# A change to a kernel

A Trainium2 kernel in raw Bass for eight cores. Each change is traced through the code before it is run; then its result is given, and at the end why.

## The inputs

From the reference program:

~~~python
kernel_name = 'mk_xattn_ffn_d2_seqx_r8_2c94a7'
~~~

The reference program's inputs, by name, type and shape, before any split over the cores:

~~~text
x: float32 [32, 128, 128]
ctx_1024: float32 [32, 128, 128]
L0_xattn_Wq: float32 [128, 128]
L0_xattn_bq: float32 [128]
L0_xattn_Wk: float32 [128, 128]
L0_xattn_bk: float32 [128]
L0_xattn_Wv: float32 [128, 128]
L0_xattn_bv: float32 [128]
L0_xattn_Wo: float32 [128, 128]
L0_xattn_bo: float32 [128]
L0_ffn_clip_x: float32 [1]
L0_ffn_clip_down: float32 [1]
L0_ffn_w_gate: float32 [352, 128]
L0_ffn_w_up: float32 [352, 128]
L0_ffn_w_down: float32 [128, 352]
L1_xattn_Wq: float32 [128, 128]
L1_xattn_Wk: float32 [128, 128]
L1_xattn_Wv: float32 [128, 128]
L1_xattn_bv: float32 [128]
L1_xattn_Wo: float32 [128, 128]
L1_xattn_bo: float32 [128]
L1_ffn_gate_w: float32 [16, 128]
L1_ffn_expert_bias: float32 [16]
L1_ffn_w1: float32 [16, 128, 128]
L1_ffn_w2: float32 [16, 128, 128]
L1_ffn_w3: float32 [16, 128, 128]
L1_ffn_sw1: float32 [128, 128]
L1_ffn_sw2: float32 [128, 128]
L1_ffn_sw3: float32 [128, 128]
~~~

## The kernel

This version passes the check below. Parts that the changes do not touch are left out, as marked.

~~~python
from contextlib import ExitStack, contextmanager
import concourse.bass as bass
from concourse import mybir
F32 = mybir.dt.float32
F16 = mybir.dt.float16
BF16 = mybir.dt.bfloat16
ALU = mybir.AluOpType
ACT = mybir.ActivationFunctionType
AX = mybir.AxisListType
P = 128
B = 32
S = 128
D = 128
# ... lines 14 to 17 left out
CB = 4
CT = CB * S
# ... lines 20 to 22 left out
OB = B // CORES
# ... lines 24 to 27 left out
E = 16
# ... lines 29 to 42 left out
LOSCALE = 2048.0
# ... lines 44 to 51 left out
def build(nc, x, ctxT, w, consts, outT):
    ds = bass.ds
    with ExitStack() as top:
        def sb(name, shape, dt=F32):
            return top.enter_context(nc.sbuf_tensor(name, shape, dt))
        def sem(name):
            return top.enter_context(nc.semaphore(name))
        X = sb("X", [P, B, D])
# ... lines 60 to 68 left out
        identf = packed[:, 0:P]
# ... lines 70 to 78 left out
        onesf = sb("onesf", [P, P])
# ... lines 80 to 82 left out
        HL = sb("HL", [P, 2, 4, CT], F16)
        KD = sb("KD", [P, 2, HG, CT], F16)
        QDW = sb("QDW", [P, 2, NG * HG * CT // 2])
        QD = [QDW[:, u, :].bitcast(F16).rearrange("p (g h t) -> p g h t", g=NG, h=HG) for u in range(2)]
        KPB = sb("KPB", [P, 2, NG, CT], F16)
        KP = [KPB[:, u] for u in range(2)]
        VR = sb("VR", [P, 3, CB, H, VS])
        HOWN = sb("HOWN", [P, NI, CT])
# ... lines 91 to 100 stand in the diff
            nc.vector.tensor_copy(MEAN[:, :], moments[:, b:b + CB, 0])
            nc.vector.tensor_scalar(VAR[:, :], moments[:, b:b + CB, 1], EPS, None, ALU.add).then_inc(step, 1)
            dve.wait_ge(step, 2)
            nc.vector.tensor_tensor(NWS[:, :], RSTD[:, :], RSTD[:, :], ALU.mult).then_inc(step, 1)
            dve.wait_ge(step, 3)
            nc.vector.scalar_tensor_tensor(NWS[:, :], NWS[:, :], -0.5, VAR[:, :], ALU.mult, ALU.mult).then_inc(step, 1)
            dve.wait_ge(step, 4)
            nc.vector.scalar_tensor_tensor(RSTD[:, :], NWS[:, :], 1.5, RSTD[:, :], ALU.add, ALU.mult).then_inc(step, 1)
# ... lines 109 to 118 left out
        def q_stores(scratch, u):
            rows = scratch.rearrange("(m n d) t -> m d n t", n=3, d=DK)
            return [(rows[:, :, n, :], HL[:, u, part, :]) for n, part in ((0, q_hi), (1, q_hi), (2, q_lo))]
# ... lines 122 to 130 left out
        WARM_START, WARM_FILL, WARM_FFN, WARM_DOWN, WARM_L1, WARM_MOE = 10, 3, 5, 7, 9, 5
        WARM_AFTER_DOWN, WARM_STEP = 11, 1
        def layer(L):
            t = f"L{L}"
# ... lines 135 to 141 stand in the diff
            else:
                PIECES = []
            order = {(c, p): n for n, (_, c, p) in enumerate(PIECES)}
            at_step = {}
# ... lines 146 to 149 left out
            START = -12 if first else 0
            HALVES = [slice(n * CT // 2, (n + 1) * CT // 2) for n in range(2)]
            stats_step = {}
            for b in range(nb if first else 0):
# ... lines 154 to 161 stand in the diff
                    return bank[6]
                return bank[(0, 1, 6, 5)[p]] if first and c == 0 else bank[5]
            def q_slot(c):
                return c % 2
            def v_slot(c):
                return c % RING_V if first else V_SLOT1
            with ExitStack() as own:
                def osb(name, shape, dt=F32):
                    return own.enter_context(nc.sbuf_tensor(f"{name}{L}", shape, dt))
                XN = osb("XN", [P, 2, CB, D])
                XNT = osb("XNT", [P, 2, CT])
                PT = osb("PT", [P, 2, NG, HG * S])
                OT = osb("OT", [P, 2, 2 * S])
                M = osb("M", [P, 2, H])
                MT = osb("MT", [H, 2, S], F16)
                REC = osb("REC", [P, 2, H])
# ... lines 178 to 190 left out
                piece_mm, kept, low = (sem(f"{n}_{t}") for n in ("piece_mm", "piece_kept", "low_made"))
                stored_q = [sem(f"q_stored{u}_{t}") for u in range(2)]
                prob_in = [sem(f"probs_operands_loaded{u}_{t}") for u in range(2)]
                s_mm, maxed = sem(f"scores_ready_{t}"), sem(f"maxima_taken_{t}")
# ... lines 195 to 202 left out
                root = sem(f"own_root_{t}")
                NPROB = (1 if first else 0) + HG
                def wait(eng, semaphore, value):
                    if value > 0:
# ... lines 207 to 214 stand in the diff
                        def load_ctx(c):
                            if c >= 2:
                                sp.wait_ge(piece_mm, order[c - 2, V_PIECE] + 1)
                            col = c % NC
                            sp.dma_start(CX[:, c % 2, :], ctxT[:, col * CT:(col + 1) * CT]).then_inc(cx_in[c % 2], 16)
                        def store(c, piece, stores, done):
                            if first:
                                sp.wait_ge(kept, order[c, piece] + 1)
                            else:
                                sp.wait_ge(kept, 4)
                            for n, (dst, src) in enumerate(stores):
                                if n == len(stores) - 1:
                                    if first:
                                        sp.wait_ge(low, low_order[c, piece] + 1)
                                    else:
                                        sp.wait_ge(low, 2)
# ... lines 231 to 290 left out
                    def _(pool):
                        count = [0]
                        def link(ins):
                            count[0] += 1
                            ins.then_inc(pstep, 1)
                            pool.wait_ge(pstep, count[0])
                        def normalise(which, moments, aggregated, c, out, done):
                            b = slice(c * CB, (c + 1) * CB)
                            full = [P, CB, D]
# ... lines 300 to 310 left out
                            nc.gpsimd.tensor_tensor(out, out, r.unsqueeze(2).to_broadcast(full), ALU.mult).then_inc(done, 1)
                        def normalise_in(c):
                            if c >= 2:
                                pool.wait_ge(piece_mm, order[c - 2, XT_PIECE] + 1)
# ... lines 315 to 318 left out
                        def add_bias(c):
# ... lines 320 to 323 left out
                            nc.gpsimd.tensor_tensor(xs, xs, BO[:, L, :].unsqueeze(1).to_broadcast([P, CB, D]),
                                                    ALU.add).then_inc(biased, 1)
                        def split_weights(n):
# ... lines 327 to 331 left out
                            nc.gpsimd.tensor_tensor(lo, w_raw[:, :], hi, ALU.subtract).then_inc(w_split, 1)
                        def load_weights(n):
# ... lines 334 to 337 left out
                            pool.dma_start(raw[:, 0:E, :], w[a]).then_inc(w_in, 16)
                            pool.dma_start(raw[:, E, :], w[b]).then_inc(w_in, 16)
# ... lines 340 to 361 left out
                    def _(pe):
                        def piece(c, p):
# ... lines 364 to 366 left out
                            if not first or n >= 4 and (c, p) != (1, V_PIECE):
                                wait(pe, kept, n)
                                wait(pe, low, sum(order[cp] < n for cp in LOWS))
                            if first and (c, p) == (1, V_PIECE):
                                pe.wait_ge(kept, order[0, XT_PIECE] + 1)
                            if p == XT_PIECE:
                                for j in range(CB):
                                    pe.wait_ge(xn0, c + 1 if first else j + 1)
                                    ins = nc.tensor.transpose(out[:, j * S:(j + 1) * S], XN[:, u, j, :], identf)
# ... lines 376 to 379 left out
                            if p == V_PIECE:
                                for j in range(CB):
                                    ins = nc.tensor.matmul(out[:, j * D:(j + 1) * D], CX[:, u, j * S:(j + 1) * S],
                                                           WV[:, weights, :], start=True, stop=True)
                            if p == Q_PIECE:
                                pe.wait_ge(kept, order[c, XT_PIECE] + 1)
                                ins = nc.tensor.matmul(out[:, :], WQ[:, weights, :], XNT[:, u, :], start=True, stop=True)
                            ins.then_inc(piece_mm, 1)
                        def scores(b, half):
# ... lines 389 to 398 stand in the diff
                            if first and half == 0 and b % CB == 0:
                                pe.wait_ge(kept, order[c, Q_PIECE] + 1)
                                pe.wait_ge(spread, c + 1)
                            if not first and half == 0 and b % 2 == 0:
                                pe.wait_ge(kept, 2 + b // 2 + 1)
                            for k in range(2):
                                rows = slice(R * (2 * half + k), R * (2 * half + k + 1))
                                ins = nc.tensor.matmul(bank[at + k], HL[rows, u, q_hi, tok], KD[rows, u, :, tok],
                                                       start=first, stop=True, tile_position=(rows.start, 0))
                            ins.then_inc(s_mm, 1)
                        def scores_T(b, g):
# ... lines 410 to 416 stand in the diff
                            if g == 0:
                                if b % CB == 0:
                                    pe.wait_ge(prob_in[u], 16 * NPROB * (c // 2 + 1))
# ... lines 420 to 422 left out
                        def turn_maxima(b):
                            pe.wait_ge(maxed, 2 * b + 2)
                            wait(pe, m_kept, b)
                            wait(pe, normed, b - TL)
                            if first and b == 0:
                                pe.wait_ge(kept, order[1, V_PIECE] + 1)
                            nc.tensor.transpose(bank[6][0:H, 0:S], M[:, b % 2, :], identf).then_inc(m_turned, 1)
                        def product_v(b):
                            if b == 0:
                                pe.wait_ge(otz, 1)
                            wait(pe, ot_kept, b)
                            for half in range(2):
                                pe.wait_ge(exped, b * NG + 2 * half + 2)
# ... lines 436 to 445 left out
                        def turn_out(b):
                            pe.wait_ge(ot_kept, b + 1)
                            wait(pe, m_kept, min(b + TL + 1, nb))
                            wait(pe, normed, b)
# ... lines 450 to 453 left out
                        def turn_normed(b):
                            pe.wait_ge(normed, b + 1)
                            wait(pe, added, b)
                            if first and b == 0:
                                pe.wait_ge(biases_made, 1)
                            nc.tensor.transpose(bank[7][:, 0:S], OQ[:, b % 2, :], identf).then_inc(of_turned, 1)
# ... lines 460 to 474 left out
                        else:
                            warm(WARM_L1)
                            for n, half in enumerate(HALVES):
                                for j in (2 * n, 2 * n + 1):
                                    pe.wait_ge(xn0, j + 1)
                                    ins = nc.tensor.transpose(bank[5 + n][:, j % 2 * S:(j % 2 + 1) * S], XN[:, 0, j, :], identf)
                                ins.then_inc(piece_mm, 1)
                                warm(WARM_STEP)
                            for n, half in enumerate(HALVES):
                                pe.wait_ge(kept, n + 1)
                                nc.tensor.matmul(bank[4 + n][:, 0:CT // 2], WQ[:, 1, :], XNT[:, 0, half],
                                                 start=True, stop=True).then_inc(piece_mm, 1)
                        for s in range(START, LAST):
                            t_, o = s - TL, s - TL - 1
                            if alive(s):
# ... lines 490 to 496 stand in the diff
                            if alive(o - 2):
# ... lines 498 to 504 stand in the diff
                            if alive(s):
                                scores(s, 1)
                            if alive(t_):
# ... lines 508 to 515 stand in the diff
                                pe.wait_ge(maxed, 2 * nb)
                                pe.wait_ge(kept, len(PIECES))
                                pe.wait_ge(low, len(LOWS))
                                ffn_weights_tensor(pe)
                            if first and s == 2:
                                turn_biases()
                            if alive(t_):
                                scores_T(t_, 3)
                            if alive(o - 1):
                                turn_normed(o - 1)
                            if alive(o):
                                turn_out(o)
                    @block.scalar
                    def _(act):
                        def keep_piece(c, p):
                            u = q_slot(c)
                            weights = 1 if not first or c == chunks else 0
                            act.wait_ge(piece_mm, order[c, p] + 1)
# ... lines 534 to 556 left out
                        def probs(b, g):
                            act.wait_ge(st_mm, b * NG + g + 1)
                            wait(act, pv, 2 * (b - 2) + g // 2 + 1)
                            nc.scalar.activation(PT[:, b % 2, g, :], bank[2 + g % 2], ACT.Exp, scale=SCALE).then_inc(exped, 1)
                        def keep_maxima(b):
                            act.wait_ge(m_turned, b + 1)
                            wait(act, m_in[b % 2], 16 * (b // 2))
                            nc.scalar.mul(MT[:, b % 2, :], bank[6][0:H, 0:S], -1.0 / MSCALE).then_inc(m_kept, 1)
                        def keep_out_T(b):
                            act.wait_ge(pv, 2 * b + 2)
                            wait(act, turned, b - 1)
                            nc.scalar.copy(OT[:, b % 2, :], bank[4][:, 0:2 * S]).then_inc(ot_kept, 1)
                        def keep_out_F(b):
                            act.wait_ge(of_turned, b + 1)
                            wait(act, proj, b - 1)
                            nc.scalar.copy(OF[:, b % 2, :], bank[7][:, 0:S]).then_inc(of_kept, 1)
                        if first:
# ... lines 574 to 578 left out
                            nc.scalar.activation(SIG[:, 0:1], onesf[:, 0:1], ACT.Exp)
                        else:
                            for n, half in enumerate(HALVES):
                                act.wait_ge(piece_mm, n + 1)
                                nc.scalar.copy(XNT[:, 0, half], bank[5 + n][:, 0:CT // 2]).then_inc(kept, 1)
                            for n, half in enumerate(HALVES):
                                act.wait_ge(piece_mm, 2 + n + 1)
                                nc.scalar.activation(HL[:, 0, q_hi, half], bank[4 + n][:, 0:CT // 2], ACT.Identity,
                                                     bias=bqk[:, 1, 0:1]).then_inc(kept, 1)
                        for s in range(START, LAST):
                            t_, o = s - TL, s - TL - 1
                            if first and s == -5:
                                nc.scalar.activation(QDW[:, 0, :], onesf[:, 0:1].to_broadcast([P, NG * HG * CT // 2]),
                                                     ACT.Copy, scale=0.0).then_inc(zeroed[0], 1)
# ... lines 593 to 606 stand in the diff
                                act.wait_ge(biases_mm, 1)
# ... lines 608 to 617 stand in the diff
                    def _(dve):
                        def stats_in(b):
                            if b % CB == 0:
                                dve.wait_ge(x_in[b // CB], 16)
                            nc.vector.bn_stats(STATS[:, 0, b, :], X[:, b, :]).then_inc(st0, 1)
# ... lines 623 to 625 left out
                        def make_low(c, p):
# ... lines 627 to 629 left out
                            dve.wait_ge(kept, order[c, p] + 1)
                            nc.vector.scalar_tensor_tensor(HL[:, u, part + 1, :], piece_bank(c, p), bqk[:, weights, bias:bias + 1],
                                                           HL[:, u, part, :], ALU.add, ALU.subtract).then_inc(low, 1)
                        def spread_k(c):
                            u = q_slot(c)
                            dve.wait_ge(kept, order[c, K_PIECE] + 1)
# ... lines 636 to 641 left out
                        def normalise(b):
                            dve.wait_ge(turned, b + 1)
                            wait(dve, of_turned, b - 1)
                            out = bank[6][:, 0:2 * S].rearrange("p (h v) -> p h v", v=HV)
                            nc.vector.reciprocal(REC[:, b % 2, :].unsqueeze(2), out[:, :, DK:DK + 1]).then_inc(recd, 1)
                            dve.wait_ge(recd, b + 1)
                            nc.vector.tensor_tensor(OQ[:, b % 2, :].rearrange("p (h d) -> p h d", d=DK), out[:, :, 0:DK],
                                                    REC[:, b % 2, :].unsqueeze(2).to_broadcast([P, H, DK]),
                                                    ALU.mult).then_inc(normed, 1)
                        def maxima(b, half):
                            if half == 0:
                                wait(dve, m_turned, b - 1)
                            dve.wait_ge(s_mm, 2 * b + half + 1)
                            at = 512 * max_bank(b, half)
                            nc.vector.tensor_reduce(M[:, b % 2, 2 * HG * half:2 * HG * (half + 1)],
                                                    PS[:, at:at + 1024].rearrange("p (h t) -> p h t", t=S),
                                                    AX.X, ALU.max).then_inc(maxed, 1)
                        def residual(b):
# ... lines 660 to 662 left out
                            nc.vector.tensor_tensor(X[:, b, :], bank[7][:, S:S + D], X[:, b, :], ALU.add).then_inc(added, 1)
                        def stats_out(b):
                            dve.wait_ge(added, b + 1)
                            nc.vector.bn_stats(STATS[:, 1, b, :], X[:, b, :]).then_inc(st1, 1)
# ... lines 667 to 675 left out
                        def normalise_own():
                            chunk_root(dve, MV0, 0, root)
                            for b in range(OB):
                                ins = nc.vector.tensor_scalar(XN[:, 0, b, :], X[:, b, :], MEAN[:, b:b + 1],
                                                              RSTD[:, b:b + 1], ALU.subtract, ALU.mult)
# ... lines 681 to 684 left out
                        else:
                            normalise_own()
                            for n, half in enumerate(HALVES):
                                dve.wait_ge(kept, 2 + n + 1)
                                nc.vector.scalar_tensor_tensor(HL[:, 0, q_lo, half], bank[4 + n][:, 0:CT // 2], bqk[:, 1, 0:1],
                                                               HL[:, 0, q_hi, half], ALU.add, ALU.subtract).then_inc(low, 1)
                        for s in range(START, LAST):
# ... lines 692 to 699 stand in the diff
                            if alive(s):
                                maxima(s, 0)
                            if alive(o - 2):
                                residual(o - 2)
                            for b in stats_step.get(s, []):
                                stats_in(b)
                            if alive(o - 2):
                                stats_out(o - 2)
                            if alive(s):
# ... lines 709 to 714 left out
                            if alive(o - 2):
# ... lines 716 to 728 left out
                        if first:
# ... lines 730 to 735 left out
                            dve.wait_ge(agg1, nb)
# ... lines 737 to 777 left out
        def prepare_vector(dve):
# ... lines 779 to 781 left out
            nc.vector.memset(onesf[:, :], 1.0).then_inc(const_made, 1)
# ... lines 783 to 788 left out
        def warm(matmuls):
            for _ in range(matmuls):
                nc.tensor.matmul(bank[7][:, 3 * P:4 * P], onesf[:, :], onesf[:, :], start=True, stop=True)
# ... lines 792 to 808 left out
        def ffn_weights_vector(dve):
            count = [0]
            def link(ins):
                count[0] += 1
                ins.then_inc(chain, 1)
# ... lines 814 to 827 left out
            def round_tiles(k):
                def stage():
                    linked()
                    for m in range(k * NI, (k + 1) * NI):
                        rows = WR[0:ROWS[m % NI], m, :]
                        ins = nc.vector.tensor_scalar(rows, rows, ISW[0:ROWS[m % NI], m:m + 1], MAGIC, ALU.mult, ALU.add)
                    link(ins)
                return stage
            def round_down():
                link(nc.vector.tensor_scalar(WDR[:, :], WDR[:, :], ISW[:, 2 * NI:], MAGIC, ALU.mult, ALU.add))
            def clip_tiles():
                linked()
                nc.vector.tensor_scalar(WR[:, :, :], WR[:, :, :], MAGIC, QMAX, ALU.subtract, ALU.min).then_inc(quantised, 1)
            def clip_down():
                nc.vector.tensor_scalar(WDR[:, :], WDR[:, :], MAGIC, QMAX, ALU.subtract, ALU.min).then_inc(quantised, 1)
# ... lines 843 to 856 stand in the diff
                link(nc.vector.tensor_scalar(SIG[:, :], SIG[:, :], 1.0, None, ALU.add))
            def sigmoid():
                linked()
                link(nc.vector.reciprocal(SIG[:, :], SIG[:, :]))
            return [largest, largest_down, scales, inverses, round_tiles(0), round_tiles(1), round_down, clip_tiles,
                    clip_down, diagonal, select_columns, select(0), select(1), sigmoid_sum, sigmoid]
        def ffn_weights_tensor(pe):
            pe.wait_ge(quantised, 2)
            for k in range(2):
                for i, rows in enumerate(ROWS):
                    nc.tensor.transpose(bank[k][:, P * i:P * i + rows], WR[0:rows, NI * k + i, :], identf[0:rows, 0:rows])
            for i, rows in enumerate(ROWS):
                out = bank[i][:, INNER:INNER + D] if i < NI - 1 else bank[5][0:rows, 0:D]
                nc.tensor.transpose(out, WDR[:, P * i:P * i + rows], identf)
            pe.wait_ge(sd_made, 1)
            nc.tensor.matmul(bank[5][:, D:2 * D], onesf[:, :], sd_diag[:, :], start=True, stop=True).then_inc(w_turned, 1)
# ... lines 873 to 879 left out
        def ffn():
# ... lines 881 to 884 left out
            with ExitStack() as own:
                def osb(name, shape, dt=F32):
                    return own.enter_context(nc.sbuf_tensor(name, shape, dt))
# ... lines 888 to 904 left out
                maxed = sem("hidden_maxed")
# ... lines 906 to 927 left out
                with nc.Block() as block:
                    @block.vector
                    def _(dve):
                        count = [0]
                        def link(ins):
                            count[0] += 1
                            ins.then_inc(step, 1)
                            dve.wait_ge(step, count[0])
# ... lines 936 to 943 left out
                        def product(n, i):
# ... lines 945 to 947 left out
                            nc.vector.tensor_tensor(hidden_of(n)[:, i, :], up_bank[m % RING], SL[:, m % RING, :],
                                                    ALU.mult).then_inc(hid, 1)
# ... lines 950 to 953 left out
                        def last_maximum(n):
                            dve.wait_ge(hid_last, n + 1)
                            rows = ROWS[LAST_TILE]
                            nc.vector.tensor_reduce(CM[0:rows, LAST_TILE:, n], hidden_of(n)[0:rows, LAST_TILE:, :], AX.X,
                                                    ALU.max, apply_absolute_value=True).then_inc(maxed, 1)
                        nc.vector.tensor_reduce(AMX[:, 0, 0:1], CMX[:, :], AX.X, ALU.max).then_inc(x_max, 1)
# ... lines 960 to 963 left out
                        nc.vector.tensor_scalar(SWX[:, :], SW[:, 0:2 * NI], SACT[:, 0:1], None, ALU.mult).then_inc(x_scale, 1)
# ... lines 965 to 974 left out
                        dve.wait_ge(maxed, NC)
                        link(nc.vector.tensor_reduce(CMS[:, :], CM[:, :, :], AX.X, ALU.max))
                        link(nc.vector.tensor_tensor(CMS[:, :], CMS[:, :], SWX[:, NI:], ALU.mult))
                        nc.vector.tensor_reduce(AMX[:, 1, 0:1], CMS[:, :], AX.X, ALU.max).then_inc(h_max, 1)
# ... lines 979 to 989 left out
                        nc.vector.tensor_scalar(HQ[:, 0, :], own, MAGIC, None, ALU.subtract).then_inc(h_first, 1)
# ... lines 991 to 1003 left out
                    def _(pool):
# ... lines 1005 to 1009 left out
                        def product(n):
                            m = n * NI + LAST_TILE
                            pool.wait_ge(up_kept, n + 1)
                            if n >= OWN + 2:
                                pool.wait_ge(maxed, n - 1)
                            rows = ROWS[LAST_TILE]
                            nc.gpsimd.tensor_tensor(hidden_of(n)[0:rows, LAST_TILE, :], UL[0:rows, n % 2, :],
                                                    SL[0:rows, m % RING, :], ALU.mult).then_inc(hid_last, 1)
# ... lines 1018 to 1021 left out
                        nc.gpsimd.tensor_scalar(last, last, RS[0:rows, LAST_TILE:], MAGIC, ALU.mult,
                                                ALU.add).then_inc(h_last, 1)
# ... lines 1024 to 1027 left out
                        nc.gpsimd.tensor_scalar(HQ[0:rows, LAST_TILE, :], last, MAGIC, None,
                                                ALU.subtract).then_inc(h_last, 1)
                    @block.tensor
                    def _(pe):
                        def whole_amax(which, part, whole):
                            pe.wait_ge(part, 1)
                            nc.tensor.transpose(amax_bank[0:1, 0:P], AMX[:, which, 0:1], identf).then_inc(amax_row, 1)
# ... lines 1035 to 1047 left out
                        def gate_up(*which):
                            def stage(n):
                                for i in which:
                                    m, rows = n * NI + i, ROWS[i]
                                    if i == 0:
                                        pe.wait_ge(xq, n + 1)
                                    if m >= 2:
                                        pe.wait_ge(silu, m - 1)
                                    nc.tensor.matmul(bank[m % 2][0:rows, :], WGT[:, 0, P * i:P * i + rows], XQ[:, n % 2, :],
                                                     start=True, stop=True).then_inc(gate_mm, 1)
                                    up_read(pe, m - RING)
                                    nc.tensor.matmul(up_bank[m % RING][0:rows, :], WGT[:, 1, P * i:P * i + rows],
                                                     XQ[:, n % 2, :], start=True, stop=True).then_inc(up_mm, 1)
                            return stage
# ... lines 1062 to 1077 left out
                    def _(act):
# ... lines 1079 to 1088 left out
                        def gate_silu(*which):
                            def stage(n):
                                for i in which:
# ... lines 1092 to 1096 left out
                                    if i == LAST_TILE:
                                        act.wait_ge(up_mm, m + 1)
                                        product_done(act, m - 2 * NI)
                                        nc.scalar.copy(UL[0:rows, n % 2, :], up_bank[m % RING][0:rows, :]).then_inc(up_kept, 1)
                            return stage
                        nc.scalar.activation(RS[:, 0:1], onesf[:, 0:1], ACT.Silu)
# ... lines 1103 to 1109 left out
        W1, W3, W2 = ([part[:, n * n_w:(n + 1) * n_w].rearrange("p (e i) -> p e i", i=D) for part in (w_hi, w_lo)]
                      for n in range(3))
        def moe():
            TOK = OB * S
# ... lines 1114 to 1120 stand in the diff
            with ExitStack() as own:
                def osb(name, shape, dt=F32):
                    return own.enter_context(nc.sbuf_tensor(name, shape, dt))
                XN = osb("XNR", [P, OB, D])
                XT = osb("XTR", [P, TOK])
                XH, XL = osb("XHR", [P, TOK], F16), osb("XLR", [P, TOK], F16)
                T8 = osb("T8", [P, OB, 8])
                RAW, ABOVE, EQ, SC = (osb(n, [P, OB, E]) for n in ("RAW", "ABOVE", "EQ", "SC"))
                BI, CUT = osb("BI", [P, OB, E + TOPK]), osb("CUT", [P, OB, E + TOPK])
# ... lines 1130 to 1137 stand in the diff
                HH, HL = (osb(n, [P, SLOTS, TOK], F16) for n in ("HH", "HLE"))
                YT = osb("YT", [P, TOK])
                xn, turned, x_kept, x_hi, x_lo = (sem(f"m_{n}") for n in ("normed", "turned", "xt_kept", "x_hi", "x_lo"))
                logits, chain, ex = sem("m_logits"), sem("router_chain"), sem("router_exp")
                gates, g_turned, g_kept = sem("gates"), sem("gates_turned"), sem("gates_kept")
# ... lines 1143 to 1147 left out
                full = [P, OB, E]
                ybank, gbanks, rbank = bank[4], (bank[5], bank[6]), bank[7]
# ... lines 1150 to 1156 left out
                with nc.Block() as block:
                    @block.tensor
                    def _(pe):
                        def split_product(out, weights, e, hi, lo, first, last):
                            nc.tensor.matmul(out, weights[0][:, e, :], hi, start=first, stop=False, skip_group_check=True)
                            nc.tensor.matmul(out, weights[0][:, e, :], lo, start=False, stop=False, skip_group_check=True)
                            return nc.tensor.matmul(out, weights[1][:, e, :], hi, start=False, stop=last,
                                                    skip_group_check=True)
                        def gate_up(j):
                            k, e = j % 2, order[j]
                            if j >= 2:
                                pe.wait_ge(silu, j - 1)
                            split_product(bank[k][:, :], W1, e, XH[:, :], XL[:, :], True, True).then_inc(gate_mm, 1)
                            if j >= 2:
                                pe.wait_ge(product, j - 1)
                            split_product(bank[2 + k][:, :], W3, e, XH[:, :], XL[:, :], True, True).then_inc(up_mm, 1)
                        def spread_gates(j):
                            e = order[j]
                            if e == SHARED:
                                return
                            if j == 1:
                                pe.wait_ge(g_kept, 1)
                            if j >= 3:
                                pe.wait_ge(hid, j - 1)
                            nc.tensor.matmul(gbanks[j % 2][:, :], SEL[:, e, :], GT[:, :],
                                             start=True, stop=True).then_inc(spread, 1)
# ... lines 1183 to 1205 stand in the diff
                            ins = nc.tensor.transpose(rbank[0:2 * E, b * S:(b + 1) * S], GP[:, b, :], identf)
                        ins.then_inc(g_turned, 1)
                        for j in range(EN):
                            if j + AHEAD < EN:
                                gate_up(j + AHEAD)
                            if j < EN - 1:
                                spread_gates(j)
                            if j == EN - 2:
                                spread_gates(EN - 1)
                            if j >= 2:
                                down_mm(j - 2)
                        for j in (EN - 2, EN - 1):
                            down_mm(j)
                    @block.scalar
                    def _(act):
                        def make_silu(j):
                            act.wait_ge(gate_mm, j + 1)
                            if j >= 2:
                                act.wait_ge(product, j - 1)
                            nc.scalar.activation(SL[:, j % 2, :], bank[j % 2][:, :], ACT.Silu).then_inc(silu, 1)
                        def make_hi(j):
                            act.wait_ge(hid, j + 1)
# ... lines 1228 to 1246 stand in the diff
                            make_hi(j)
                        act.wait_ge(down, EN)
                        nc.scalar.copy(YT[:, :], ybank[:, :]).then_inc(yk, 1)
                        act.wait_ge(yk, 1)
                        act.dma_start(outT, YT[:, :]).then_inc(stored, 16)
# ... lines 1252 to 1261 left out
                    def _(dve):
                        count = [0]
                        def link(ins):
                            count[0] += 1
                            ins.then_inc(chain, 1)
                            dve.wait_ge(chain, count[0])
                        def make_product(j):
                            dve.wait_ge(up_mm, j + 1)
                            dve.wait_ge(silu, j + 1)
                            if j >= RING:
                                dve.wait_ge(hid, j - RING + 1)
                            nc.vector.tensor_tensor(HU[:, j % RING, :], bank[2 + j % 2][:, :], SL[:, j % 2, :],
                                                    ALU.mult).then_inc(product, 1)
                        def gate(j):
# ... lines 1276 to 1278 left out
                            if order[j] == SHARED:
                                ins = nc.vector.tensor_copy(HE[:, j % SLOTS, :], HU[:, j % RING, :])
                            else:
                                dve.wait_ge(spread, j)
# ... lines 1283 to 1289 stand in the diff
                            nc.vector.tensor_scalar(XN[:, b, :], X[:, b, :], MEAN[:, b:b + 1], RSTD[:, b:b + 1],
# ... lines 1291 to 1297 stand in the diff
                                                     EB[:, :].unsqueeze(1).to_broadcast(full), ALU.add))
                        for b in range(OB):
                            ins = nc.vector.max(T8[:, b, :], BI[:, b, 0:E])
# ... lines 1301 to 1303 left out
                            ins = nc.vector.match_replace(CUT[:, b, :], T8[:, b, :], BI[:, b, :], BIG)
                        link(ins)
                        link(nc.vector.tensor_tensor(ABOVE[:, :, :], CUT[:, :, 0:E], BI[:, :, 0:E], ALU.is_equal))
# ... lines 1307 to 1323 stand in the diff
                                                     ALU.mult))
                        link(nc.vector.tensor_copy(GH[:, :, :], EQ[:, :, :]))
# ... lines 1326 to 1333 stand in the diff
                                make_product(j + AHEAD)
                        for j in range(POOL_LOWS, EN):
                            dve.wait_ge(hid_hi, j + 1)
                            dve.wait_ge(down, j - SLOTS + 1)
                            make_low(nc.vector, j).then_inc(hid_lo_last, 1)
        k_scratch, q_scratch = ([nc.dram_tensor(f"{n}_scratch{u}", [3 * D, CT], F16, kind="Internal").ap()
# ... lines 1340 to 1373 left out
    for core in range(CORES):
# ... lines 1375 to 1388 left out
~~~

## The check

Each version is built for the chip and then run in the instruction-level simulator with its race detector on. The run must end, and the outputs must be finite and agree with the reference within bounds. A version can fail by a data race, a semaphore race, a deadlock, NaN or inf, wrong values, a read of memory that it has not written, or a refusal by the build. The simulator fills memory that was never written with NaN and refuses most reads of bytes that still belong to an earlier tile.

## Change 1, to the kernel above

~~~diff
--- before.py
+++ after.py
@@ -91,10 +91,10 @@
         EXPERTS = E + 1
         n_w = EXPERTS * D
         w_hi, w_lo = (sb(f"experts_{part}", [P, 3 * n_w], F16) for part in ("hi", "lo"))
-        SEL = sb("SEL", [P, E, P], F16)
+        SEL = sb("SEL", [2 * E, E, P], F16)
         GW = sb("GW", [P, E])
         EB = sb("EB", [P, E])
-        sel_col = sb("sel_col", [P, E])
+        sel_col = sb("sel_col", [2 * E, E])
         PS = top.enter_context(nc.psum_tensor("PS", [P, 8 * 512], F32))
         bank = [PS[:, n * 512:(n + 1) * 512] for n in range(8)]
         def chunk_root(dve, moments, b, step):
@@ -135,7 +135,7 @@
             first = L == 0
             nb = B if first else OB
             chunks = nb // CB
-            TL = 3 if first else OB
+            TL = 3 if first else 2
             if first:
                 PIECES = [(4 * c + p - (5 if c else 9), c, p) for c in range(chunks) for p in range(4)]
                 PIECES += [(4 * chunks + p - 5, chunks, p) for p in (K_PIECE, V_PIECE)]
@@ -154,8 +154,6 @@
                 stats_step.setdefault(b - (12 if b < 2 * CB + 2 else LEAD), []).append(b)
             LAST = nb + TL + 3
             def max_bank(b, half):
-                if not first and (b, half) == (nb - 1, 1):
-                    return 4
                 return 2 * half if b < TL else 0
             def piece_bank(c, p):
                 if first and (c, p) == (1, V_PIECE):
@@ -207,8 +205,6 @@
                         eng.wait_ge(semaphore, value)
                 def alive(b):
                     return 0 <= b < nb
-                def late(s):
-                    return not first and s == nb
                 with nc.Block() as block:
                     @block.sync
                     def _(sp):
@@ -389,10 +385,7 @@
                             c = b // CB
                             u, tok = q_slot(c), slice(b % CB * S, (b % CB + 1) * S)
                             at = max_bank(b, half)
-                            if at < 4:
-                                wait(pe, maxed, 2 * b + half - (1 if b < TL else 0))
-                            else:
-                                pe.wait_ge(low, 2)
+                            wait(pe, maxed, 2 * b + half - (1 if b < TL else 0))
                             for k in range(2):
                                 if not first:
                                     nc.tensor.matmul(bank[at + k], identb, maskS, start=True, stop=False)
@@ -410,7 +403,7 @@
                             c = b // CB
                             u, tok = q_slot(c), slice(b % CB * S, (b % CB + 1) * S)
                             if g == 0 and b == 0:
-                                pe.wait_ge(maxed, 2 * TL if first else 2 * (nb - 1))
+                                pe.wait_ge(maxed, 2 * TL)
                             wait(pe, exped, b * NG + g - 1)
                             if not first:
                                 nc.tensor.matmul(bank[2 + g % 2], identb, maskT, start=True, stop=False)
@@ -490,7 +483,7 @@
                                 scores(s, 0)
                             if first and 0 <= s < TL:
                                 warm(WARM_FILL)
-                            if not first and alive(s):
+                            if not first and 0 <= s < TL:
                                 warm(WARM_STEP)
                             if alive(t_):
                                 scores_T(t_, 0)
@@ -498,7 +491,7 @@
                                 project_out(o - 2)
                             if alive(t_):
                                 scores_T(t_, 1)
-                            if alive(s - 1) and not late(s):
+                            if alive(s - 1):
                                 turn_maxima(s - 1)
                             if alive(o):
                                 product_v(o)
@@ -508,8 +501,6 @@
                                 scores_T(t_, 2)
                             if first and 0 <= s < TL:
                                 warm(WARM_FILL)
-                            if late(s):
-                                turn_maxima(s - 1)
                             for c, p in at_step.get(s, []):
                                 piece(c, p)
                             if first and s == LAST - 1:
@@ -593,14 +584,12 @@
                             if alive(t_):
                                 probs(t_, 0)
                                 probs(t_, 1)
-                            if alive(s - 1) and not late(s):
+                            if alive(s - 1):
                                 keep_maxima(s - 1)
                             if alive(o):
                                 keep_out_T(o)
                             if alive(t_):
                                 probs(t_, 2)
-                            if late(s):
-                                keep_maxima(s - 1)
                             for c, p in at_step.get(s, []):
                                 keep_piece(c, p)
                             if first and s == 2:
@@ -608,10 +597,10 @@
                                 nc.scalar.copy(BO[:, :, :], bank[7][:, 0:2 * D]).then_inc(biases_made, 1)
                                 act.wait_ge(clips_in, 16 * len(clip_loads))
                                 nc.scalar.activation(SIG[:, :], clips[:, :], ACT.Exp, scale=-1.0).then_inc(expd, 1)
+                            if alive(t_):
+                                probs(t_, 3)
                             if alive(o - 1):
                                 keep_out_F(o - 1)
-                            if alive(t_):
-                                probs(t_, 3)
                         if first:
                             ffn_weights_act(act)
                     @block.vector
@@ -692,8 +681,9 @@
                             o = s - TL - 1
                             if first and s == START + OB:
                                 prepare_biases(dve)
-                            if s == (START + OB if first else nb):
-                                wait(dve, maxed, 0 if first else 2 * nb)
+                            if s == START + (OB if first else 1):
+                                if not first:
+                                    dve.wait_ge(low, 2)
                                 nc.vector.memset(bank[4][:, 0:2 * S], 0.0).then_inc(otz, 1)
                             if alive(o - 1):
                                 normalise(o - 1)
@@ -843,14 +833,14 @@
             def diagonal():
                 nc.vector.tensor_scalar(sd_diag[:, :], identf, SW[:, 2 * NI:], None, ALU.mult).then_inc(sd_made, 1)
             def select_columns():
-                link(nc.vector.scalar_tensor_tensor(sel_col[:, :], identf[:, E:2 * E], 1.0 / LOSCALE,
-                                                    identf[:, 0:E], ALU.mult, ALU.add))
+                link(nc.vector.scalar_tensor_tensor(sel_col[:, :], identf[0:2 * E, E:2 * E], 1.0 / LOSCALE,
+                                                    identf[0:2 * E, 0:E], ALU.mult, ALU.add))
             def select(part):
                 def stage():
                     if part == 0:
                         linked()
                     e = slice(part * E // 2, (part + 1) * E // 2)
-                    nc.vector.tensor_copy(SEL[:, e, :], sel_col[:, e].unsqueeze(2).to_broadcast([P, E // 2, P]))
+                    nc.vector.tensor_copy(SEL[:, e, :], sel_col[:, e].unsqueeze(2).to_broadcast([2 * E, E // 2, P]))
                 return stage
             def sigmoid_sum():
                 dve.wait_ge(expd, 1)
@@ -1114,7 +1104,7 @@
             EN = E + 1
             SHARED = E
             order = [SHARED] + list(range(E))
-            AHEAD = 5
+            AHEAD = 3
             RING = AHEAD + 2
             SLOTS = 4
             POOL_LOWS = EN - 2
@@ -1130,8 +1120,7 @@
                 CNT = osb("CNT", [P, OB])
                 GH = osb("GH", [P, OB, E], F16)
                 GP = osb("GP", [P, OB, 2 * E])
-                GT = osb("GT", [P, TOK], F16)
-                SG, SD = osb("SG", [P, OB, E]), osb("SD", [P, OB, E])
+                GT = osb("GT", [2 * E, TOK], F16)
                 SL = osb("SLE", [P, 2, TOK])
                 HU = osb("HU", [P, RING, TOK])
                 HE = osb("HE", [P, SLOTS, TOK])
@@ -1183,23 +1172,24 @@
                         def down_mm(j):
                             k = j % SLOTS
                             low_made(pe, j)
-                            ins = split_product(ybank[:, :], W2, order[j], HH[:, k, :], HL[:, k, :], False, j == EN - 1)
+                            ins = split_product(ybank[:, :], W2, order[j], HH[:, k, :], HL[:, k, :], j == 0, j == EN - 1)
                             ins.then_inc(down, 1)
-                        for b in range(OB):
-                            nc.tensor.matmul(ybank[:, b * S:(b + 1) * S], X[:, b, :], identf, start=b == 0,
-                                             stop=False, skip_group_check=True)
+                            if j == 0:
+                                for b in range(OB):
+                                    nc.tensor.matmul(ybank[:, b * S:(b + 1) * S], X[:, b, :], identf, start=False,
+                                                     stop=False, skip_group_check=True)
+                        warm(WARM_MOE)
                         for b in range(OB):
                             pe.wait_ge(xn, b + 1)
                             ins = nc.tensor.transpose(rbank[:, b * S:(b + 1) * S], XN[:, b, :], identf)
                         ins.then_inc(turned, 1)
-                        pe.wait_ge(x_lo, 1)
-                        gate_up(0)
                         pe.wait_ge(x_kept, 1)
                         for b in range(OB):
                             ins = nc.tensor.matmul(gbanks[0][:, b * E:(b + 1) * E], XT[:, b * S:(b + 1) * S], GW[:, :],
                                                    start=True, stop=True)
                         ins.then_inc(logits, 1)
-                        for j in range(1, AHEAD):
+                        pe.wait_ge(x_lo, 1)
+                        for j in range(AHEAD):
                             gate_up(j)
                         pe.wait_ge(gates, 1)
                         for b in range(OB):
@@ -1228,19 +1218,19 @@
                             if j >= SLOTS:
                                 act.wait_ge(down, j - SLOTS + 1)
                             nc.scalar.copy(HH[:, j % SLOTS, :], HE[:, j % SLOTS, :]).then_inc(hid_hi, 1)
-                        nc.scalar.activation(YT[:, 0:1], onesf[:, 0:1], ACT.Silu)
                         act.wait_ge(turned, 1)
+                        nc.scalar.copy(XT[:, :], rbank[:, :]).then_inc(x_kept, 1)
+                        act.wait_ge(x_kept, 1)
                         nc.scalar.copy(XH[:, :], rbank[:, :]).then_inc(x_hi, 1)
-                        act.wait_ge(x_lo, 1)
-                        nc.scalar.copy(XT[:, :], rbank[:, :]).then_inc(x_kept, 1)
-                        for j in range(3):
-                            make_silu(j)
+                        nc.scalar.activation(YT[:, 0:1], XT[:, 0:1], ACT.Silu)
+                        make_silu(0)
+                        nc.scalar.activation(YT[:, 1:2], XT[:, 0:1], ACT.Exp)
                         act.wait_ge(ex, 1)
-                        nc.scalar.activation(EQ[:, :, :], SC[:, :, :], ACT.Silu).then_inc(ex, 1)
-                        for j in range(3, AHEAD):
-                            make_silu(j)
+                        nc.scalar.activation(EQ[:, :, :], SC[:, :, :], ACT.Exp).then_inc(ex, 1)
+                        make_silu(1)
+                        make_silu(2)
                         act.wait_ge(g_turned, 1)
-                        nc.scalar.copy(GT[0:2 * E, :], rbank[0:2 * E, :]).then_inc(g_kept, 1)
+                        nc.scalar.copy(GT[:, :], rbank[0:2 * E, :]).then_inc(g_kept, 1)
                         for j in range(EN):
                             if j + AHEAD < EN:
                                 make_silu(j + AHEAD)
@@ -1283,7 +1273,6 @@
                                 ins = nc.vector.tensor_tensor(HE[:, j % SLOTS, :], HU[:, j % RING, :],
                                                               gbanks[j % 2][:, :], ALU.mult)
                             ins.then_inc(hid, 1)
-                        nc.vector.memset(GT[:, :], 0.0)
                         nc.vector.memset(BI[:, :, E:], -BIG)
                         chunk_root(dve, MV1, 0, root)
                         for b in range(OB):
@@ -1291,7 +1280,6 @@
                                                     ALU.subtract, ALU.mult).then_inc(xn, 1)
                         dve.wait_ge(x_hi, 1)
                         nc.vector.tensor_tensor(XL[:, :], rbank[:, :], XH[:, :], ALU.subtract).then_inc(x_lo, 1)
-                        make_product(0)
                         dve.wait_ge(logits, 1)
                         nc.vector.tensor_copy(RAW[:, :, :], gbanks[0][:, 0:OB * E])
                         link(nc.vector.tensor_tensor(BI[:, :, 0:E], gbanks[0][:, 0:OB * E].rearrange("p (b e) -> p b e", b=OB),
@@ -1307,17 +1295,10 @@
                         link(nc.vector.scalar_tensor_tensor(SC[:, :, :], ABOVE[:, :, :], -BIG, RAW[:, :, :],
                                                             ALU.mult, ALU.add))
                         link(nc.vector.tensor_reduce(CNT[:, :], SC[:, :, :], AX.X, ALU.max))
-                        nc.vector.scalar_tensor_tensor(SC[:, :, :], SC[:, :, :], -1.0, CNT[:, :].unsqueeze(2).to_broadcast(full),
-                                                       ALU.add, ALU.subtract).then_inc(ex, 1)
-                        make_product(1)
-                        dve.wait_ge(ex, 1)
-                        link(nc.vector.reciprocal(SG[:, :, :], SC[:, :, :]))
-                        make_product(2)
+                        nc.vector.tensor_tensor(SC[:, :, :], SC[:, :, :], CNT[:, :].unsqueeze(2).to_broadcast(full),
+                                                ALU.subtract).then_inc(ex, 1)
+                        make_product(0)
                         dve.wait_ge(ex, 2)
-                        link(nc.vector.tensor_tensor(SG[:, :, :], EQ[:, :, :], SG[:, :, :], ALU.mult))
-                        link(nc.vector.tensor_scalar(SD[:, :, :], SG[:, :, :], -1.0, 1.0, ALU.mult, ALU.add))
-                        link(nc.vector.reciprocal(SD[:, :, :], SD[:, :, :]))
-                        link(nc.vector.tensor_tensor(EQ[:, :, :], SG[:, :, :], SD[:, :, :], ALU.mult))
                         link(nc.vector.tensor_reduce(CNT[:, :], EQ[:, :, :], AX.X, ALU.add))
                         link(nc.vector.reciprocal(CNT[:, :], CNT[:, :]))
                         link(nc.vector.tensor_tensor(EQ[:, :, :], EQ[:, :, :], CNT[:, :].unsqueeze(2).to_broadcast(full),
@@ -1326,8 +1307,8 @@
                         nc.vector.tensor_copy(GP[:, :, 0:E], GH[:, :, :])
                         link(nc.vector.tensor_tensor(GP[:, :, E:], EQ[:, :, :], GH[:, :, :], ALU.subtract))
                         nc.vector.tensor_scalar(GP[:, :, E:], GP[:, :, E:], LOSCALE, None, ALU.mult).then_inc(gates, 1)
-                        for j in range(3, AHEAD):
-                            make_product(j)
+                        make_product(1)
+                        make_product(2)
                         for j in range(EN):
                             gate(j)
                             if j + AHEAD < EN:
~~~

### Trace

1. Hunks in order.
- `SEL` and `sel_col` shrink from 128 to 2E = 32 partitions.
- Layer 1: `TL` goes 4 to 2, the special bank 4 in `max_bank` goes, `late` goes, the bank-0 wait in `scores` becomes plain, and `scores_T` waits `2 * TL`.
- Layer 1: warm only for `0 <= s < TL`; `turn_maxima`/`keep_maxima` stay in their early place.
- ACT, both layers: `probs(t_, 3)` moves before `keep_out_F(o - 1)`.
- DVE: the bank 4 memset in layer 1 moves to s = 1 behind `low` 2.
- `select_columns`/`select` use 32 partitions.
- MoE: `AHEAD` goes 5 to 3 (`RING` 5), `GT` is [32, TOK], `SG`/`SD` go, the X addition moves into `down_mm(0)`, a warm is added, PE/ACT/DVE are reordered, and the silu-based exponential becomes `Exp`.

2. `SEL`: is the selection still right on 32 rows? `identf[0:32, 16:32]`/2048 + `identf[0:32, 0:16]` puts 1 at row e and 1/2048 at row 16+e of column e. `GP` is [P, OB, 32], its transpose fills `rbank[0:32]`, and ACT copies that into all of `GT`. The matmul contracts 32 rows on both sides, starting at partition 0. The zero memset of `GT` served only rows 32 to 127, which no longer exist. All operands start in quadrant 0.

3. Layer 1 scores: nb = 4, TL = 2, LAST = 9. Banks: b=0 and b=1 use 0,1 for half 0 and 2,3 for half 1; b=2,3 use 0,1 for both.
- Waits `2b + half - (1 if b < TL)`: (1,0) waits 1, so maxima(0,0) has left banks 0,1; (1,1) waits 2.
- (2,0) waits 4, (2,1) waits 5, (3,1) waits 7. Each previous reader of the same pair is finished.
- `scores_T(0, 0)` at s=2 takes bank 2 and waits `maxed` 4, which is maxima(1,1), the last user of banks 2,3. This closes.

4. Can that wait hang? scores(1,1) is issued at s=1, before s=2. On DVE, maxima(1,1) sits in s=1 behind the memset, which waits `low` 2. Both `low` increments come from DVE instructions issued before the loop, which need `kept` 3 and 4 from ACT code before its loop. No cycle.

5. Bank 4 in layer 1: is the memset at s=1 early for anyone? The Q matmul for half 0 writes `bank[4][:, 0:256]`, ACT reads it for `kept` 3, and DVE reads it for the first `low`. `dve.wait_ge(low, 2)` stands behind both, as make-low waited for `kept`. No scores reach bank 4 any more. `product_v(0)` at s=3 waits `otz` 1. Bits over columns 0:256 are set by the Q matmul, so accumulation without a start would add to zeros; the product's flags are left out, but zero is the seed that the Trainium skill's PSUM page calls safe either way. Half 1 lives in bank 5, untouched.

6. Bank 6 in layer 1. s=3: `turn_maxima(2)` waits maxed 6 and m_kept 2; ACT keeps it; `turn_out(0)` waits m_kept min(3,4)=3. s=4: DVE `normalise(0)` needs `turned` 1; `turn_maxima(3)` waits `normed` 3-2=1, so DVE has read bank 6; `turn_out(1)` waits m_kept 4. s=5: `turn_out(2)` waits m_kept 4, normed 2. At s=8, o=5, so `residual(3)` runs and the last step suffices. Writers and readers alternate under waits.

7. Do ACT and PE agree on order at a middle step? PE: T0, T1, turn_maxima, product_v, scores half 1, T2, T3, turn_normed, turn_out. ACT: probs 0, 1, keep_maxima, keep_out_T, probs 2, probs 3, keep_out_F. T3 waits `exped` 4b+2, which is probs 1; T2 waits 4b+1. keep_out_F needs `of_turned` from turn_normed, after T3 on PE. The new ACT order follows PE's. `project_out` comes in the next step. The same holds in layer 0 with TL=3. The loads that fill `m_in` and `prob_in` are in left-out lines; keep_maxima(0), at s=1, is ahead of scores_T(0) at s=2.

8. Warm: bank 7 columns 384:512 in layer 1 at s=0,1. The first bank 7 reader there is keep_out_F(0) at s=4, after `of_turned` from the in-order PE. The Trainium skill's PSUM page says matmuls complete in program order. In MoE the warm writes `rbank` before the transposes overwrite those columns, and the first reader waits `turned`.

9. `rbank` in MoE: can ACT and DVE read it together, a collision? ACT reads for `XT`, waits `x_kept`, reads for `XH`, increments `x_hi`; DVE waits `x_hi` 1, then reads for `XL`. ACT next touches `rbank` after `g_turned`. PE writes it again only after `gates`, on DVE behind the `XL` operation. Separated. The two table-warming activations read `XT` after `act.wait_ge(x_kept, 1)` and write `YT` columns, which the final copy overwrites behind `act.wait_ge(down, EN)`; PE makes those `down` increments after waiting for later `silu` counts.

10. Gate arithmetic: `SC` is RAW for chosen experts and RAW − BIG otherwise, less the maximum, so at most 0. Exp lies in [0,1], the sum is at least 1, and the reciprocal is finite. The old form gave exp(x−max−1), normalised equally. `ex`: DVE makes 1, ACT waits 1 and makes 2, DVE waits 2; the increments are ordered, and `CNT` is rewritten after that.

11. MoE start by hand. PE: transposes, logits (x_kept), x_lo, gate_up(0), gate_up(1), gate_up(2) waiting silu 1 and product 1. ACT: silu 0, waits ex 1, Exp, silu 1, silu 2 (product 1), GT copy. DVE: logits chain, ex, product 0 (up_mm 1, silu 1), ex 2, gates, products 1, 2. Silu 0 needs nothing after ex, and product 0 precedes the ex 2 wait. PE waits `gates` after gate_up(2), which product 0 has released. No cycle.

12. Steady state: PE j=0 gate_up(3) needs silu 2, product 2. Middle j=5: gate_up(8) needs silu 7 and product 7, that is product(6), which DVE makes in iteration 3. `make_product(5)` reuses `HU[0]` and waits `hid` 1. spread(3) into bank 6 waits `hid` 2, gate(1) done. make_hi(8) waits down 5, which PE gives at j=6. Tail: spread(16) at j=15 waits `hid` 15, gate(14), whose spread came at j=14; down_mm(15), (16) follow after the loop. DVE's products end at iteration 13 with index 16. Counts agree. Bank 5's logits were read by DVE before `gates`, so spread(2) is safe.

13. `ybank`: `down_mm(0)` has `first` true over the full 512 columns, clearing and setting the bits; the four X products with `start=False` add in place, and later ones add. The `down` increment precedes the X products, but the last reader waits `down` 17, and PE matmuls complete in order. X is not written in this phase in any printed line.

14. Forecast: the shortened layer 1 schedule and MoE lead both balance. The riskiest new access is the early memset of bank 4, closed by `dve.wait_ge(low, 2)`; next is scores_T taking bank 2, closed by `pe.wait_ge(maxed, 2 * TL)`. What remains uncertain is the left-out load code. A pass is expected.

Verdict before the run: it passes the check (chance of passing: 90 in 100).

### Result

The version passed the check. It also gave the right result on a Trainium2 chip.

## Why change 1 passed

A near version failed with a data race:

~~~text
RaceCondition: Single-core race (core 0)
WRITE(PS) without proper synchronization with prior op READ(PS) which is DVE instruction #464, but this WRITE is only synchronized with DVE instructions through #463.
[cut]
~~~

From that version to this one:

~~~diff
--- before.py
+++ after.py
@@ -683,4 +683,6 @@
                                 prepare_biases(dve)
                             if s == START + (OB if first else 1):
+                                if not first:
+                                    dve.wait_ge(low, 2)
                                 nc.vector.memset(bank[4][:, 0:2 * S], 0.0).then_inc(otz, 1)
                             if alive(o - 1):
~~~

The place most easily broken is `nc.vector.memset(bank[4][:, 0:2 * S], 0.0)`, which layer 1 now issues at s = 1. Columns 0:256 of bank 4 hold the first half of Q. The Q matmul writes them, ACT reads them for `kept` 3, and DVE's first low-part `scalar_tensor_tensor` before the loop reads them for `low` 1.

The code rule is that the overwrite must stand behind a wait on a completion count covering that read, or behind an explicit drain. `dve.wait_ge(low, 2)` covers both low-part reads; through their own `kept` waits it also covers ACT's reads and the matmuls.

The near version lacks only that wait. Its message reports a write to `PS` ordered after DVE #463 but not after the read #464. The writer is not named, but the added wait stands directly before the memset and counts only the two low-part reads, of which only the first reads bank 4: the write is the memset, and #464 is the first low-part read. DVE queue order did not satisfy the detector. In the printed layer 1 code SP's `store` also waits for `low` 2, but nothing that DVE waits for up to the memset follows from that store: `scores` waits there for `kept` 3, not for `low`.

The earlier kernel was protected differently: PE's `scores` for (nb - 1, 1) waited `low` 2, and the memset at s = nb waited `maxed` 8.

The VectorE page measures stale same-engine read-after-write; it gives no measurement for this read-then-write order. The near version's effect on a chip is not run.

The trace in hindsight. Step 5 decided it, naming the memset at s = 1 and closing it with `dve.wait_ge(low, 2)`; step 14 ranked it riskiest. The recounts hold: `maxed` 4 before bank 2 is reused, m_kept 3 for `turn_out(0)`, product(6) in iteration 3, and the last product index 16 at iteration 13.

Step 5 on `product_v`'s flags and step 7 on the loads behind `m_in` and `prob_in` rest on left-out lines. The pass, with the right result on a chip, settles those doubts for this version.

To carry over. When a VectorE memset of a PSUM bank is moved earlier, find the last VectorE read of those columns and check for a wait on a completion count covering that read, or an explicit drain, since queue order alone did not satisfy the detector here.
